# A change to a kernel

A Trainium2 kernel in raw Bass. Each change is traced through the code before it is run; then its result is given, and at the end why.

## The inputs

From the reference program:

~~~python
kernel_name = 'mk_vit_tower_cls_d2_tok_img768_r4_ea8677'
~~~

The reference program's inputs, by name, type and shape:

~~~text
x: float32 [32, 3, 96, 96]
cls_tok: float32 [1, 1, 192]
L0_tok_W: float32 [768, 192]
L0_tok_b: float32 [192]
L0_tok_positions: float32 [1, 192, 14, 14]
L0_tok_cls_embedding: float32 [1, 1, 192]
L0_attn_A_w1: float32 [192, 384]
L0_attn_A_b1: float32 [384]
L0_attn_A_w2: float32 [384, 16]
L0_attn_A_b2: float32 [16]
L0_attn_B_w1: float32 [192, 384]
L0_attn_B_b1: float32 [384]
L0_attn_B_w2: float32 [384, 16]
L0_attn_B_b2: float32 [16]
L0_attn_C_w1: float32 [192, 384]
L0_attn_C_b1: float32 [384]
L0_attn_C_w2: float32 [384, 16]
L0_attn_C_b2: float32 [16]
L0_attn_d_w1: float32 [192, 192]
L0_attn_d_b1: float32 [192]
L0_attn_d_w2: float32 [192, 192]
L0_attn_d_b2: float32 [192]
L0_attn_D_param: float32 [192]
L0_attn_log_dt: float32 [192]
L0_ffn_Wr: float32 [8, 192]
L0_ffn_Wi: float32 [8, 768, 192]
L0_ffn_bi: float32 [8, 768]
L0_ffn_Wo: float32 [8, 192, 768]
L0_ffn_bo: float32 [8, 192]
L1_attn_down_W: float32 [192, 96]
L1_attn_down_b: float32 [96]
L1_attn_up_W: float32 [96, 192]
L1_attn_up_b: float32 [192]
L1_attn_f_in_W: float32 [96, 384]
L1_attn_f_conv_w: float32 [192, 4]
L1_attn_f_conv_b: float32 [192]
L1_attn_f_xproj_W: float32 [192, 56]
L1_attn_f_dt_W: float32 [24, 192]
L1_attn_f_dt_b: float32 [192]
L1_attn_f_A_log: float32 [192, 16]
L1_attn_f_D: float32 [192]
L1_attn_f_out_W: float32 [192, 96]
L1_attn_f_ln_g: float32 [96]
L1_attn_f_ln_b: float32 [96]
L1_attn_b_in_W: float32 [96, 384]
L1_attn_b_conv_w: float32 [192, 4]
L1_attn_b_conv_b: float32 [192]
L1_attn_b_xproj_W: float32 [192, 56]
L1_attn_b_dt_W: float32 [24, 192]
L1_attn_b_dt_b: float32 [192]
L1_attn_b_A_log: float32 [192, 16]
L1_attn_b_D: float32 [192]
L1_attn_b_out_W: float32 [192, 96]
L1_attn_b_ln_g: float32 [96]
L1_attn_b_ln_b: float32 [96]
L1_ffn_router_w: float32 [8, 192]
L1_ffn_router_b: float32 [8]
L1_ffn_expert_w: float32 [8, 192, 192]
L1_ffn_expert_b: float32 [8, 192]
~~~

## The kernel

This version passes the check below. Parts that the changes do not touch are left out, as marked.

~~~python
import numpy as np
import concourse.bass as bass
from concourse import mybir
from contextlib import ExitStack
BATCH, SEQ, D = 32, 38, 192
GROUPS = 4
IMG = BATCH // GROUPS
T = IMG * SEQ
HALF = T // 2
GRID = 6
NP = GRID * GRID
KP, PDIM = 6, 128
DM, DR = 128, 64
PK = T + HALF
NSEQ = PK // SEQ
NS = 16
NC = 2
STEPS = NS // NC
FB = 128 // NS
QB = 2
# ... lines 21 to 27 stand in the diff
BN, RANK = 96, 24
TILES, TW = 3, 102
STARTS = (0, 101, 202)
EPS = 1e-5
A_MIN, A_MAX = 1e-13, 3e22
RESTART = 1e16
PAIRS = GROUPS * TILES * TW * 2
CAP_BLOCKS = -(-GROUPS * TILES * TW // 128)
BLOCKS = (PAIRS + EXPERTS * 127) // 128
assert BLOCKS % 3 == 0
SCATTERS = 16 * (2 * TILES + 1)
M_CHAIN = 17
NBLK = 128
def _layout(widths):
    at, out = 0, {}
    for name, width in widths:
        out[name] = (at, width)
        at += width
    return out, at
PAD = DM + DR + 2 * DR
W128A = [
    ("tok_W", KP * D), ("posm", NP), ("posr", NP), ("tok_b", 2), ("cls_m", 2), ("cls_r", 2),
    ("log_dt", 2), ("sign", 1), ("fAlog", FEAT_BLOCKS), ("bAlog", FEAT_BLOCKS),
    ("m1_w", 1344), ("m1_b", 11), ("m2_w0", 6 * NBLK), ("m2_w1", 3 * NBLK), ("m2_b", 2),
    ("d_b2", 2), ("D0", 2),
]
W128 = [
    ("ident", 128), ("gsum", 128 + MAIN_BLOCKS - 1), ("gsumr", 128 + DR + REST_BLOCKS - 1), ("d_w2", PAD), ("rank", EXPERTS),
    ("r_w", EXPERTS), ("eoff", EXPERTS), ("blk", CAP_BLOCKS), ("below", EXPERTS * EXPERTS), ("bid", BLOCKS), ("tri", TW),
    ("down", BN), ("down_b", 1), ("up", D), ("up_b", 2),
# ... lines 58 to 62 left out
W128 += [("er_w", EXPERTS), ("er_b", 1), ("ew", EXPERTS * D), ("eb", D)]
# ... lines 64 to 72 left out
    def __init__(self, sem, per_group, start=0):
        self.sem, self.per_group, self.start = sem, per_group, start
    def after(self, g, k):
        return g * self.per_group + (self.start + k)
def later(signal):
    return Signal(signal.sem, signal.per_group, GROUPS * signal.per_group)
class Stage:
    pass
def vit_tower(nc, x_p, c128a, c64a, c128, c64, sel_d, ex_m, ex_r, ex_b, out_m, out_r):
    fp32, bf16, i32, u32 = mybir.dt.float32, mybir.dt.bfloat16, mybir.dt.int32, mybir.dt.uint32
    ALU, ACT, AX = mybir.AluOpType, mybir.ActivationFunctionType, mybir.AxisListType
    with ExitStack() as ctx:
# ... lines 85 to 109 left out
        def cm(name, a=0, b=None, p=128, p0=0):
            buf, (at, width) = (CMA, ATA[name]) if name in ATA else (CM, AT[name])
            return buf[p0:p, at + a:at + (width if b is None else b)]
# ... lines 113 to 119 left out
        P, M, Q = Stage(), Stage(), Stage()
# ... lines 121 to 123 left out
        def residual_buffers(s, name):
            s.Hm, s.HrK = sb(name + "_Hm", [128, T]), sb(name + "_Hr", [128, T])
            s.Xm, s.XrK = sb(name + "_Xm", [128, T]), sb(name + "_Xr", [128, T])
            s.Hr, s.Xr = s.HrK[0:DR, :], s.XrK[0:DR, :]
# ... lines 128 to 167 left out
        Om = sb("Om", [128, T])
        Or = sb("Or", [DR, T])
        dAK, BBK = (sb(x, [128, SLOTS * QB * T]) for x in ("dA", "BB"))
# ... lines 171 to 184 left out
        dAq, BBq = (x[:, :].rearrange("p (a b t) -> p a b t", a=SLOTS, b=QB) for x in (dAK, BBK))
# ... lines 186 to 210 left out
        L.Hm, L.Hr, L.HrK, L.XrK, L.SQrK = P.Hm, P.Hr, P.HrK, M.XrK, P.SQrK
        HBm, HBr = HID[:, 0, :], HID[0:DR, 1, :]
        PS = ctx.enter_context(nc.psum_tensor("PS", [128, 8, 512], fp32))
# ... lines 214 to 221 left out
        h_md = nc.dram_tensor("h_md", [GROUPS, DM, T], fp32, kind="Internal").ap()
        h_rd = nc.dram_tensor("h_rd", [GROUPS, DR, T], fp32, kind="Internal").ap()
        keep_d = nc.dram_tensor("keep_d", [GROUPS, TW, TILES * (2 * EXPERTS + 4)], fp32, kind="Internal").ap()
# ... lines 225 to 234 left out
        stored, out_free = sig("stored", 32), sig("out_free", 1)
# ... lines 236 to 242 left out
        def gate_signals(s, n):
            s.logits_mm, s.logits_ready, s.logits_T = sig(n + "_logits_mm", 1), sig(n + "_logits_ready", 1), sig(n + "_logits_T", 1)
            s.gap_ready, s.ratio_ready = sig(n + "_gap_ready", 1), sig(n + "_ratio_ready", 1)
            s.acc_started, s.back_T = sig(n + "_acc_started", 1), sig(n + "_back_T", 1)
# ... lines 247 to 258 left out
        Q.gates_ready, Q.gates_T, Q.gates_T_ready, Q.bias_mm = (sig("q_" + x, 1) for x in ("gates_ready", "gates_T", "gates_T_ready", "bias_mm"))
        scan_signals(P, "p", 1)
        Q.w_ready = sig("q_w_ready", 2)
        rows_written = sig("rows_written", 2 * 96)
        landed = [sig(f"landed{i}", 2 * 32 * QSTEPS // SLOTS) for i in range(SLOTS)]
        b_times_w, decay_ready = sig("b_times_w", 2 * QSTEPS), sig("decay_ready", 2 * QSTEPS)
        q_scanned, q_product, q_summed = (sig(x, 2 * QSTEPS) for x in ("q_scanned", "q_product", "q_summed"))
        bc_mm, bc_copied, y_taken = sig("bc_mm", 4), sig("bc_copied", 4), sig("y_taken", 2)
        P.residual, M.residual, Q.residual = sig("p_residual", 1), sig("m_residual", 1), sig("q_residual", 1)
        P.chain, M.chain, Q.chain = sig("p_chain", 6), sig("m_chain", M_CHAIN), sig("q_chain", 19)
# ... lines 269 to 275 left out
        t_mm, xt_copied, wide_mm, gelu_ready = sig("t_mm", 1), sig("xt_copied", 1), sig("wide_mm", 2), sig("gelu_ready", 2)
        narrow_mm, y_copied = sig("narrow_mm", 1), sig("y_copied", 1)
        rows_ready, rows_chain, mixed = sig("rows_ready", 1), sig("rows_chain", 3), sig("mixed", TILES)
        final = Signal(sem("final"), 1, start=1)
        tok_mm = sig("tok_mm", 2)
        hid_mm, hid_ready = sig("hid_mm", 11), sig("hid_ready", 11)
        abs_ready = sig("abs_ready", 1)
        delta_mm, delta_ready, packed_x = sig("delta_mm", 1), sig("delta_ready", 1), sig("packed_x", 1)
        a_bc = sig("a_bc", STEPS)
        ap_ready, b_times_a = sig("ap_ready", STEPS), sig("b_times_a", STEPS)
        lin_mm, lin_acc = sig("lin_mm", TILES * EXPERTS // 2), sig("lin_acc", TILES * EXPERTS)
        shift_ready, shift_exp = sig("shift_ready", 1), sig("shift_exp", 1)
        bott_mm, bott_ready = sig("bott_mm", 1), sig("bott_ready", 1)
        in_mm, in_copied, conv_ready, u_ready = sig("in_mm", 2), sig("in_copied", 2), sig("conv_ready", 2), sig("u_ready", 2)
        dt24_mm, dt24_ready, dt_mm, dt_raw = sig("dt24_mm", 2), sig("dt24_ready", 2), sig("dt_mm", 2), sig("dt_raw", 2)
        abs_dt, exp_dt, log_dt_ready = sig("abs_dt", 2), sig("exp_dt", 2), sig("log_dt_ready", 2)
        y_gated, out_mm, out_copied = sig("y_gated", 2), sig("out_mm", 2), sig("out_copied", 2)
        bn_mean, bn_centred, bn_squares, bn_var = sig("bn_mean", 2), sig("bn_centred", 2), sig("bn_squares", 2), sig("bn_var", 2)
        bn_log, bn_rstd, bn_done = sig("bn_log", 2), sig("bn_rstd", 2), sig("bn_done", 2)
        y_sum, up_proj = sig("y_sum", 1), sig("up_proj", 1)
        block = ctx.enter_context(nc.Block())
        TURN_BANK, OUT_BANK, WIDE_BANK = 0, 1, 2
        HALF_FT = FT // 2
        def seqs(ap):
            return ap.rearrange("p (s t) -> p s t", t=SEQ)
        PARTS = [(slice(0, 128), slice(0, T), slice(0, T), slice(0, DM)),
                 (slice(0, DR), slice(T, PK), slice(0, HALF), slice(DM, D)),
                 (slice(DR, 128), slice(T, PK), slice(HALF, T), slice(DM, D))]
        MAIN_REST = (slice(0, T), slice(T, PK))
# ... lines 305 to 311 stand in the diff
        def over_blocks(eng, body):
            for p in range(3):
                body(0, p)
            with eng.Fori(1, BLOCKS // 3 - 1) as i:
                for p in range(3):
                    body(i, p)
            for p in range(3):
                body(BLOCKS // 3 - 1, p)
        def second_pass(eng, part_a, part_b):
# ... lines 321 to 327 stand in the diff
            part_b(GROUPS - 1, GROUPS - 2, None)
            part_a(None, GROUPS - 1)
            part_b(None, GROUPS - 1, None)
        def landings(k, c):
            return k * (QSTEPS // SLOTS) + c // SLOTS + 1
        def follower(i, p):
            return (i, p + 1) if p < 2 else (i + 1, 0)
        def previous(i, p):
            return (i, p - 1) if p else (i - 1, 2)
        def is_end(b):
            return isinstance(b, int) and b == BLOCKS - 1
        def early(b, n):
            return isinstance(b, int) and b < n
        def is_first(g):
            return isinstance(g, int) and g == 0
        def is_last(g):
            return isinstance(g, int) and g == GROUPS - 1
        @block.sync
        def _(sp):
            sp.dma_start(xp[:, :, :], x_p[0, :, :, :]).then_inc(s_x, 16)
            sp.dma_start(CMA, c128a[:, :]).then_inc(s_const[0], 16)
            sp.dma_start(CRA[0:DR, :], c64a[:, :]).then_inc(s_const[0], 16)
            for i in range(3):
                a, b = SEG128[i], SEG128[i + 1]
                sp.dma_start(CM[:, a:b], c128[:, a:b]).then_inc(s_const[i], 16)
                a, b = SEG64[i], SEG64[i + 1]
                sp.dma_start(CR[0:DR, a:b], c64[:, a:b]).then_inc(s_const[i], 16)
            sp.wait_ge(prep_pool, 2)
            zeros = slots_d.rearrange("(p j r) n -> p j (r n)", p=128, j=8)
            for j in range(8):
                sp.dma_start(zeros[:, j, :], ZERO).then_inc(s_zero, 16)
            def first(s, p, m):
                if m is not None:
                    sp.wait_ge(scan_out.sem, scan_out.after(m, 1))
                    sp.dma_start(h_md[bass.ds(m, 1), :, :].rearrange("g p t -> p (g t)"), M.Hm[:, :]).then_inc(h_stored.sem, 16)
                    sp.dma_start(h_rd[bass.ds(m, 1), :, :].rearrange("g p t -> p (g t)"), M.Hr[:, :]).then_inc(h_stored.sem, 16)
                if p is not None and not is_last(p):
                    sp.wait_ge(tok_mm.sem, tok_mm.after(p, 2))
# ... lines 366 to 372 stand in the diff
            first(None, None, GROUPS - 1)
            sp.wait_ge(table_ready, 1)
            sp.wait_ge(s_zero, 128)
            sp.wait_ge(scattered.sem, scattered.after(GROUPS, 0))
            def load_block(i, p):
                b = 3 * i + p
                place = sp.value_load(tab_rows[0:1, bass.ds(b, 1)], min_val=0, max_val=EXPERTS * CAP_BLOCKS - 1)
                expert = sp.value_load(tab_expert[0:1, bass.ds(b, 1)], min_val=0, max_val=EXPERTS - 1)
                if not early(b, 3):
                    sp.wait_ge(t_mm.sem, t_mm.after(b - 3, 1))
                sp.dma_start(XB[:, p, :], slots_d.rearrange("(a r) n -> a r n", r=128)[bass.ds(place, 1), :, :].rearrange("a r n -> r (a n)")).then_inc(s_block[p], 16)
                if not early(b, 3):
                    sp.wait_ge(narrow_mm.sem, narrow_mm.after(b - 3, 1))
                sp.dma_start(WX[:, p, :], ex_m[bass.ds(expert, 1), :, :].rearrange("e p n -> p (e n)")).then_inc(s_weights[p], 16)
                sp.dma_start(WXR[DR:128, p, :], ex_r[bass.ds(expert, 1), :, :].rearrange("e p n -> p (e n)")).then_inc(s_weights[p], 16)
                sp.dma_start(WXB[0:1, p, :], ex_b[bass.ds(expert, 1), :, :].rearrange("e p n -> p (e n)")).then_inc(s_weights[p], 16)
            over_blocks(sp, load_block)
            def load_keep(g):
                sp.dma_start(KEEP[:, :, :].rearrange("p t n -> p (t n)"), keep_d[bass.ds(g, 1), :, :].rearrange("g p n -> p (g n)")).then_inc(keep_loaded.sem, 16)
            def load_h(g):
                sp.dma_start(M.Hm[:, :], h_md[bass.ds(g, 1), :, :].rearrange("g p t -> p (g t)")).then_inc(h_loaded.sem, 16)
                sp.dma_start(M.Hr[:, :], h_rd[bass.ds(g, 1), :, :].rearrange("g p t -> p (g t)")).then_inc(h_loaded.sem, 16)
            load_keep(0)
            sp.wait_ge(h_stored.sem, h_stored.after(GROUPS, 0))
            load_h(0)
            def load_next(g):
                sp.wait_ge(mixed.sem, mixed.after(g, TILES))
                load_keep(g + 1)
                sp.wait_ge(M.residual.sem, M.residual.after(g, 1))
                load_h(g + 1)
            def store(g):
                sp.wait_ge(final.sem, final.after(g, 1))
                sp.dma_start(out_m[bass.ds(g, 1), :, :].rearrange("g p t -> p (g t)"), Om[:, :]).then_inc(stored.sem, 16)
                sp.dma_start(out_r[bass.ds(g, 1), :, :].rearrange("g p t -> p (g t)"), Or[:, :]).then_inc(stored.sem, 16)
            def store_end(g):
                sp.wait_ge(stored.sem, stored.after(g, 32))
                sp.sem_inc(out_free.sem, 1)
# ... lines 410 to 416 left out
            def read_rows(g, k, c):
                n, slot = k * QSTEPS + c, c % SLOTS
                if n >= SLOTS or not is_first(g):
                    sp.wait_ge(q_scanned.sem, q_scanned.after(g, n - SLOTS + 1))
# ... lines 421 to 428 left out
            for g in range(GROUPS):
                write_rows(g, 0)
                for c in range(QSTEPS):
# ... lines 432 to 437 left out
                for c in range(QSTEPS):
                    read_rows(g, 1, c)
                if g + 2 < GROUPS:
                    load_next(g + 1)
            for g in range(GROUPS - 2, GROUPS):
# ... lines 443 to 445 left out
        def _(pool):
            pool.sem_inc(out_free.sem, 1)
            nc.gpsimd.memset(ones_d[:, :], 1.0 / D)
            nc.gpsimd.memset(ones_bn[:, :], 1.0 / BN)
            pool.sem_inc(final.sem, 1)
# ... lines 451 to 511 left out
            def product_step(g, k, c):
                n = k * QSTEPS + c
# ... lines 514 to 520 left out
            def part_a(g, tail):
                if g is not None:
                    for c in range(QSTEPS):
                        product_step(g, 0, c)
                        h = HOOKS.get(c)
                        if not is_last(g):
# ... lines 527 to 531 left out
            def part_b(g, tail, nxt):
                if g is not None:
                    for c in range(QSTEPS):
# ... lines 535 to 537 left out
        def _(act):
# ... lines 539 to 591 left out
            def inputs(g, k):
                s = DIRS[k]
                act.wait_ge(conv_ready.sem, conv_ready.after(g, k + 1))
                nc.scalar.activation(s.UP[:, :], s.CV, ACT.Silu)
                nc.scalar.activation(s.URr[:, 0:HALF], s.CV[0:DR, T:PK], ACT.Silu)
                nc.scalar.activation(s.URr[:, HALF:T], s.CV[DR:128, T:PK], ACT.Silu).then_inc(u_ready.sem, 1)
            def projected(g, k):
                act.wait_ge(dt24_mm.sem, dt24_mm.after(g, k + 1))
                nc.scalar.activation(DT24, PS[0:RANK, Z_BANK[k], 0:T], ACT.Copy).then_inc(dt24_ready.sem, 1)
                act.wait_ge(bc_mm.sem, bc_mm.after(g, 2 * k + 1))
                nc.scalar.activation(DIRS[k].Bw, PS[:, X_BANK, 0:T], ACT.Copy).then_inc(bc_copied.sem, 1)
            def raw_steps(g, k):
                d = "fb"[k]
                act.wait_ge(bc_mm.sem, bc_mm.after(g, 2 * k + 2))
                nc.scalar.activation(DIRS[k].Cw, PS[:, X_BANK, 0:T], ACT.Copy).then_inc(bc_copied.sem, 1)
                act.wait_ge(dt_mm.sem, dt_mm.after(g, k + 1))
                for h, cols in enumerate(MAIN_REST):
                    last = nc.scalar.activation(DIRS[k].DL[:, cols], PS[:, Z_BANK[k], cols], ACT.Identity, bias=cm(d + "dtb", h, h + 1))
                last.then_inc(dt_raw.sem, 1)
            def softplus(g, k):
                s = DIRS[k]
                act.wait_ge(abs_dt.sem, abs_dt.after(g, k + 1))
                nc.scalar.activation(s.OM[:, :], s.TM[:, :], ACT.Exp, scale=-1.0).then_inc(exp_dt.sem, 1)
                act.wait_ge(exp_dt.sem, exp_dt.after(g, k + 1))
                nc.scalar.activation(LZ, s.OM[:, :], ACT.Ln, bias=1.0).then_inc(log_dt_ready.sem, 1)
            def q_decay(g, k, c):
                slot = c % SLOTS
                act.wait_ge(landed[slot].sem, landed[slot].after(g, 32 * landings(k, c)))
                for i in range(QB):
# ... lines 621 to 626 stand in the diff
                    act.wait_ge(b_times_a.sem, b_times_a.after(g, c - 1))
                    act.wait_ge(ap_ready.sem, ap_ready.after(g, c - 1))
                for h, cols in enumerate(MAIN_REST):
                    last = nc.scalar.activation(dA[:, c % 2, :, cols], PS[:, A_BANK:A_BANK + NC, cols], ACT.Exp,
                                                scale=neg_dt0[:, h:h + 1])
                last.then_inc(P.da_ready.sem, 1)
            def output(g, k):
                act.wait_ge(out_mm.sem, out_mm.after(g, k + 1))
                nc.scalar.activation(DIRS[k].YT, PS[0:BN, AFTER_BANK[k], 0:T], ACT.Copy).then_inc(out_copied.sem, 1)
            def output_rstd(g, k):
                act.wait_ge(bn_centred.sem, bn_centred.after(g, k + 1))
                nc.scalar.activation(Q.SQm[0:BN, :], Q.Cm[0:BN, :], ACT.Square).then_inc(bn_squares.sem, 1)
                act.wait_ge(bn_var.sem, bn_var.after(g, k + 1))
                power(Q, BN, PS[0:BN, AFTER_BANK[k], 0:T], bn_log, bn_rstd, g, k + 1)
            def first(s, p, m):
                if s is not None:
                    p_decay(s, 0)
                for c in range(STEPS):
                    if c == 2:
                        both_rstd(p, m)
                    if s is not None and c + 1 < STEPS:
                        p_decay(s, c + 1)
                    if c == 1:
                        if m is not None:
                            squares(M, m, 0)
                        if p is not None:
                            squares(P, p, 0)
                    if c == 3:
                        if m is not None:
# ... lines 656 to 678 left out
                        act.wait_ge(P.set_mm.sem, P.set_mm.after(p, 1))
                        nc.scalar.activation(P.V[:, :], PS[:, 7, 0:T], ACT.Identity, bias=cm("m2_b", 0, 1)).then_inc(P.set_copied.sem, 1)
                        hidden(p, 9, 11)
                if p is not None:
                    if s is not None:
                        act.wait_ge(P.c_bc.sem, P.c_bc.after(s, STEPS))
                    act.wait_ge(abs_ready.sem, abs_ready.after(p, 1))
                    nc.scalar.activation(P.S3[:, 0, :], P.V[:, :], ACT.Copy).then_inc(P.set_copied.sem, 1)
                    act.wait_ge(P.set_ready.sem, P.set_ready.after(p, 1))
                    copy_set(P, p, 1, 1, 4, cm("m2_b", 1, 2))
                    nc.scalar.activation(P.UP[:, 0:T], P.Xm[:, :], ACT.Copy)
                    nc.scalar.activation(P.UP[0:DR, T:PK], P.Xr[:, 0:HALF], ACT.Copy)
                    nc.scalar.activation(P.UP[DR:128, T:PK], P.Xr[:, HALF:T], ACT.Copy).then_inc(packed_x.sem, 1)
                    act.wait_ge(delta_mm.sem, delta_mm.after(p, 1))
                    if s is not None:
                        act.wait_ge(ap_ready.sem, ap_ready.after(s, STEPS))
                    nc.scalar.activation(P.DL[:, 0:T], PS[:, 7, 0:T], ACT.Sigmoid, bias=cm("d_b2", 0, 1))
                    nc.scalar.activation(P.DL[:, T:PK], PS[:, 7, T:PK], ACT.Sigmoid, bias=cm("d_b2", 1, 2)).then_inc(delta_ready.sem, 1)
            first_pass(act, first)
            def gelus(i, p):
                b = 3 * i + p
                if not early(b, 3):
                    act.wait_ge(narrow_mm.sem, narrow_mm.after(b - 3, 1))
                for h in range(2):
                    act.wait_ge(wide_mm.sem, wide_mm.after(b, h + 1))
                    for j in range(HALF_FT):
                        f = h * HALF_FT + j
                        last = nc.scalar.activation(HX[:, p, f, :], PS[:, WIDE_BANK + 2 * p + h, j * 128:(j + 1) * 128], ACT.Gelu,
                                                    bias=WX[:, p, FFN + FT * D + f:FFN + FT * D + f + 1])
# ... lines 708 to 719 stand in the diff
                        in_copies(g, 1)
                    if tail is not None:
                        if c == 0:
                            output(tail, 1)
                        if c == 1:
                            output_rstd(tail, 1)
                        if c == 4:
                            squares(Q, tail, 0)
                            rstd(Q, tail, 0, 5)
                        if c == 6:
                            logits(Q, tail, 5, cm("er_b", p=EXPERTS))
                        if c == 7:
                            ratio(Q, tail)
                            act.wait_ge(shift_ready.sem, shift_ready.after(tail, 1))
                            nc.scalar.activation(Q.gate[0:TW, 7], Q.gate[0:TW, 6], ACT.Exp).then_inc(shift_exp.sem, 1)
                    if g is not None:
                        if c == 1:
                            inputs(g, 1)
                        if c == 2:
                            projected(g, 1)
                        if c == 3:
                            raw_steps(g, 1)
# ... lines 742 to 754 stand in the diff
                            if tail is not None:
                                act.wait_ge(Q.residual.sem, Q.residual.after(tail, 1))
                            nc.scalar.activation(HBm, L.Hm[:, :], ACT.Copy)
                            nc.scalar.activation(HBr, L.Hr[:, :], ACT.Copy).then_inc(hb_copied.sem, 1)
                        if c == 1:
                            output_rstd(g, 0)
                    if nxt is not None:
                        if c == 2:
                            squares(L, nxt, 0)
                            rstd(L, nxt, 0, 5)
                        if c == 3:
                            act.wait_ge(bott_mm.sem, bott_mm.after(nxt, 1))
                            nc.scalar.activation(HB[:, :], PS[0:BN, 5, 0:T], ACT.Identity, bias=cm("down_b", p=BN)).then_inc(bott_ready.sem, 1)
                            in_copies(nxt, 0)
                        if c == 4:
                            inputs(nxt, 0)
                            projected(nxt, 0)
                        if c == 5:
                            raw_steps(nxt, 0)
                        if c == 6:
                            softplus(nxt, 0)
            act.wait_ge(s_const[2], 32)
            second_pass(act, part_a, part_b)
        @block.vector
        def _(dve):
            for part in (CRA[DR:128, :], CR[DR:128, :], P.HrK[DR:128, :], P.XrK[DR:128, :], P.SQrK[DR:128, :], HIDrK[DR:128, :],
                         M.HrK[DR:128, :], M.XrK[DR:128, :], Q.SQrK[DR:128, :], M.LWK[:, :], M.gateK[:, :], M.ACCK[:, :],
                         Q.HrK[DR:128, :], Q.XrK[DR:128, :], Q.LWK[:, :], Q.gateK[:, :], Q.ACCK[:, :],
                         XT[0:DR, :, 1, :], WXB[:, :, :], ones_row[:, :]):
# ... lines 784 to 798 left out
            def centre(s, src, g, li, bank):
                dve.wait_ge(s.ln_mean.sem, s.ln_mean.after(g, li + 1))
                nc.vector.tensor_tensor(s.Cm[:, :], src.Hm[:, :], PS[:, bank, 0:T], ALU.subtract).then_inc(s.ln_centred.sem, 1)
                nc.vector.tensor_tensor(s.Cr[:, :], src.Hr[:, :], PS[0:DR, bank, 0:T], ALU.subtract).then_inc(s.ln_centred.sem, 1)
# ... lines 803 to 871 left out
            def gates_rows(s, g, bank):
                dve.wait_ge(s.gates_T.sem, s.gates_T.after(g, 1))
                nc.vector.tensor_copy(s.LW, PS[0:EXPERTS, bank, 0:T]).then_inc(s.gates_T_ready.sem, 1)
            def start_sum(s, g, bank01, bank2):
                dve.wait_ge(s.bias_mm.sem, s.bias_mm.after(g, 1))
                nc.vector.tensor_copy(s.ACC[0:TW, 0:2, :], PS[0:TW, bank01, 0:2 * D].rearrange("p (t n) -> p t n", n=D))
                nc.vector.tensor_copy(s.ACC[0:TW, 2, :], PS[0:TW, bank2, 0:D]).then_inc(s.acc_started.sem, 1)
                dve.wait_ge(s.acc_started.sem, s.acc_started.after(g, 1))
# ... lines 880 to 899 left out
            def b_product(g, k, c):
                slot = c % SLOTS
# ... lines 902 to 906 left out
            def direction_step(g, k, c):
                n, slot, back = k * QSTEPS + c, c % SLOTS, k == 1
                if c == 0:
                    b_product(g, k, 0)
                if c + 1 < QSTEPS:
# ... lines 912 to 918 left out
            def tokens(g):
                for k in range(2):
                    Hs, rows, pos, cls, bank = ((P.Hm, 128, posb_m, "cls_m", 7), (P.Hr, DR, posb_r, "cls_r", 4))[k]
# ... lines 922 to 929 left out
            def first_scan_input(g):
# ... lines 931 to 936 left out
                for rows, cols, toks, feats in PARTS:
                    x, h, D0 = (P.Xm, P.Hm, cm("D0", 0, 1)) if feats.start == 0 else (P.Xr, P.Hr, cm("D0", 1, 2, p=DR))
# ... lines 939 to 941 left out
            def first_scan_output(g, before):
# ... lines 943 to 946 left out
                for rows, cols, toks, feats in PARTS:
                    h = M.Hm if feats.start == 0 else M.Hr
# ... lines 949 to 988 left out
            def gated_output(g, k):
                d, s = "fb"[k], DIRS[k]
                dve.wait_ge(q_summed.sem, q_summed.after(g, (k + 1) * QSTEPS))
# ... lines 992 to 1060 left out
            dve.wait_ge(slots_ready.sem, slots_ready.after(GROUPS, 0))
# ... lines 1062 to 1105 left out
                rows_links[0] += 1
                ins.then_inc(rows_chain.sem, 1)
                dve.wait_ge(rows_chain.sem, rows_chain.after(g, rows_links[0]))
            def find_rows(g):
                rows_links[0] = 0
                (L, q, oh1, oh2, L2, w), _ = gate_views(M)
                dve.wait_ge(keep_loaded.sem, keep_loaded.after(g, 16))
                db = delta.unsqueeze(1).broadcast_to([TW, TILES, EXPERTS])
                nc.vector.tensor_tensor(q, oh1, db, ALU.mult)
                rows_link(g, nc.vector.tensor_tensor(L, oh2, db, ALU.mult))
                nc.vector.tensor_reduce(L2[:, :, 0], q, AX.X, ALU.add)
                rows_link(g, nc.vector.tensor_reduce(L2[:, :, 1], L, AX.X, ALU.add))
                rows_link(g, nc.vector.tensor_tensor(w[:, :, 0:2], L2[:, :, 0:2], KEEP[:, :, 2 * EXPERTS + 2:2 * EXPERTS + 4], ALU.add))
                nc.vector.tensor_copy(slot_u[:, :, :], w[:, :, 0:2]).then_inc(rows_ready.sem, 1)
            find_rows(0)
            def combine(g):
                dve.wait_ge(gathered.sem, gathered.after(g, 16 * 2 * TILES))
                for t in range(TILES):
                    last = nc.vector.tensor_scalar(M.ACC[0:TW, t, :], GA[:, t, 0, :], KEEP[:, t, 2 * EXPERTS:2 * EXPERTS + 1], None, ALU.mult)
                last.then_inc(M.acc_started.sem, 1)
                dve.wait_ge(M.acc_started.sem, M.acc_started.after(g, 1))
                for t in range(TILES):
                    nc.vector.scalar_tensor_tensor(M.ACC[0:TW, t, :], GA[:, t, 1, :], KEEP[:, t, 2 * EXPERTS + 1:2 * EXPERTS + 2],
                                                   M.ACC[0:TW, t, :], ALU.mult, ALU.add).then_inc(mixed.sem, 1)
            def second_mixture(g, u):
                t, j = u // 4, u % 4
                dve.wait_ge(lin_mm.sem, lin_mm.after(g, u + 1))
                for e in (2 * j, 2 * j + 1):
                    nc.vector.scalar_tensor_tensor(Q.ACC[0:TW, t, :], PS[0:TW, (4, 7)[u % 2], (e % 2) * D:(e % 2 + 1) * D],
# ... lines 1135 to 1146 stand in the diff
                            output_centre(tail, 1)
                        if c == 2:
                            output_norm(tail, 1)
                            dve.wait_ge(bn_done.sem, bn_done.after(tail, 2))
                            nc.vector.tensor_tensor(YS[:, 0, :], YS[:, 0, :], YS[:, 1, :], ALU.add).then_inc(y_sum.sem, 1)
                        if c == 4:
                            centre(Q, Q, tail, 0, 5)
                        if c == 7:
                            links[Q] = 0
                            gates_top(Q, tail, 4)
                    if g is not None:
                        if c == 4:
                            size_of_steps(g, 1)
                        if c == 6:
                            steps(g, 1)
                        if c == 1:
                            if tail is not None:
                                dve.wait_ge(out_mm.sem, out_mm.after(tail, 2))
                            convolve(g, 1)
                        if c == 2 and not is_last(g):
                            find_rows(g + 1)
                    if tail is not None:
                        if c == 3:
                            dve.wait_ge(up_proj.sem, up_proj.after(tail, 1))
                            nc.vector.scalar_tensor_tensor(Q.Hm[:, :], PS[:, 5, 0:T], cm("up_b", 0, 1), HBm, ALU.add, ALU.add)
                            nc.vector.scalar_tensor_tensor(Q.Hr[:, :], PS[0:DR, 4, 0:T], cm("up_b", 1, 2, p=DR), HBr, ALU.add, ALU.add).then_inc(Q.residual.sem, 1)
                            dve.wait_ge(Q.residual.sem, Q.residual.after(tail, 1))
                        if c == 5:
                            scale(Q, tail, 0)
# ... lines 1176 to 1189 stand in the diff
                    if tail is not None and c == 0:
                        start_sum(Q, tail, 5, 4)
                    if nxt is not None:
                        if c == 0:
                            combine(nxt)
                        if c == 1:
                            dve.wait_ge(M.back_T.sem, M.back_T.after(nxt, 1))
                            dve.wait_ge(h_loaded.sem, h_loaded.after(nxt, 32))
                            if g is not None:
                                dve.wait_ge(hb_copied.sem, hb_copied.after(g, 1))
                            nc.vector.tensor_tensor(L.Hm[:, :], M.Hm[:, :], PS[:, 5, 0:T], ALU.add)
                            nc.vector.tensor_tensor(L.Hr[:, :], M.Hr[:, :], PS[0:DR, 6, 0:T], ALU.add).then_inc(M.residual.sem, 1)
                            dve.wait_ge(M.residual.sem, M.residual.after(nxt, 1))
                        if c == 2:
                            centre(L, L, nxt, 0, 5)
                        if c == 3:
                            scale(L, nxt, 0)
                        if c == 4:
                            if g is not None:
                                dve.wait_ge(out_mm.sem, out_mm.after(g, 1))
                            convolve(nxt, 0)
                        if c == 6:
                            size_of_steps(nxt, 0)
                        if c == 7:
                            steps(nxt, 0)
                    if g is not None:
                        if c == 1:
                            output_centre(g, 0)
                        if c == 2:
# ... lines 1219 to 1230 stand in the diff
            pe.wait_ge(prep_pool, 1)
            pe.wait_ge(blank, BLANKS + 1)
            pe.wait_ge(sel_ready, 2)
            def mm(out, lhsT, rhs, first, last):
                return nc.tensor.matmul(out, lhsT, rhs, start=first, stop=last)
            def both(out, s, wm, wr):
                mm(out, wm, s.Xm[:, :], True, False)
                return mm(out, wr, s.XrK[:, :], False, True)
            def mean(s, src, g, li, bank):
                mm(PS[:, bank, 0:T], ones_d[:, :], src.Hm[:, :], True, False)
                mm(PS[:, bank, 0:T], ones_d[:, :], src.HrK[:, :], False, True).then_inc(s.ln_mean.sem, 1)
            def variance(s, g, li, bank):
                pe.wait_ge(s.ln_squares.sem, s.ln_squares.after(g, 2 * li + 2))
                mm(PS[:, bank, 0:T], ones_d[:, :], s.SQm, True, False)
                mm(PS[:, bank, 0:T], ones_d[:, :], s.SQrK[:, :], False, True).then_inc(s.ln_var.sem, 1)
            def hidden(g, first, last):
                for j in range(first, last):
                    a, b = j * 128, j * 128 + 128
                    if HIDDEN_BEFORE[j] is not None:
                        pe.wait_ge(hid_ready.sem, hid_ready.after(g, HIDDEN_BEFORE[j] + 1))
                    wr = cr("m1_w", a, b)
                    both(PS[:, HIDDEN_BANKS[j], 0:T], P, cm("m1_w", a, b), wr).then_inc(hid_mm.sem, 1)
            def broadcast(s, bank, buf, state):
                for i in range(NC):
                    mm(PS[:, bank + i, 0:T], SEL[:, state + i:state + i + 1].broadcast_to([128, 128]), s.S3[:, buf, 0:T], True, True)
                for i in range(NC):
                    for rows, cols, toks, _ in PARTS[1:]:
                        last = mm(PS[rows, bank + i, cols], SEL[:, state + i:state + i + 1].broadcast_to([128, DR]), s.S3[:, buf, toks], True, True)
                return last
# ... lines 1260 to 1286 left out
            def biases(s, g, bank01, bank2, bias):
                pe.wait_ge(s.gates_T_ready.sem, s.gates_T_ready.after(g, 1))
                for t, a in enumerate(STARTS):
                    out = PS[0:TW, bank01, t * D:(t + 1) * D] if t < 2 else PS[0:TW, bank2, 0:D]
                    last = mm(out, s.LWK[:, a:a + TW], bias, True, True)
                last.then_inc(s.bias_mm.sem, 1)
            def back(s, g, bank_m, bank_r):
# ... lines 1294 to 1297 left out
                last.then_inc(s.back_T.sem, 1)
# ... lines 1299 to 1329 left out
            def sum_step(g, k, c):
                n = k * QSTEPS + c
# ... lines 1332 to 1503 left out
            def second_mixture(g, beside, u):
                t, j, bank = u // 4, u % 4, (4, 7)[u % 2]
                if u == 0:
                    pe.wait_ge(Q.acc_started.sem, Q.acc_started.after(g, 1))
                elif u == 1:
                    if beside is not None:
                        pe.wait_ge(bn_log.sem, bn_log.after(beside, 1))
                elif u >= 2:
# ... lines 1512 to 1515 left out
            def part_a(g, tail):
# ... lines 1517 to 1519 left out
                if tail is not None:
                    pe.wait_ge(final.sem, final.after(tail, 0))
                if g is not None:
                    project_half(1, 1).then_inc(in_mm.sem, 1)
                if tail is not None:
                    sum_step(tail, 1, QSTEPS - 1)
                for n in range(QSTEPS):
                    c = HOOKS.get(n)
                    if tail is not None:
                        if c == 0:
                            direction_out(tail, 1)
                        if c == 4:
                            variance(Q, tail, 0, 5)
                        if c == 6:
                            logits(Q, tail, 5, cm("er_w", 0, 128), cr("er_w", 0, 128))
                    if g is not None and c == 2:
                        project_states(g, 1)
                    if g is not None and n:
                        sum_step(g, 0, n - 1)
                    if tail is not None:
                        if c == 1:
                            direction_var(tail, 1)
                        if c == 2:
                            pe.wait_ge(y_sum.sem, y_sum.after(tail, 1))
                            mm(PS[:, 5, 0:T], cm("up", 0, DM, p=BN), YS[:, 0, :], True, True)
                            mm(PS[:, 4, 0:T], cm("up", DM, DM + 128, p=BN), YS[:, 0, :], True, True).then_inc(up_proj.sem, 1)
                        if c == 3:
                            pe.wait_ge(Q.residual.sem, Q.residual.after(tail, 1))
                            mean(Q, Q, tail, 0, 5)
                        if c == 6:
                            logits_T(Q, tail, 4)
                    if g is not None and c == 2:
                        project_steps(g, 1)
                if tail is not None:
                    gates_T(Q, tail, 5)
# ... lines 1555 to 1566 stand in the diff
                    if tail is not None and c is not None and 2 <= c < STEPS - 1:
                        second_mixture(tail, g, 2 * c - 2)
                    if g is not None and n:
                        sum_step(g, 1, n - 1)
                    if g is not None and c == 1:
# ... lines 1572 to 1577 stand in the diff
                            pe.wait_ge(M.residual.sem, M.residual.after(nxt, 1))
                            mean(L, L, nxt, 0, 5)
                        if c == 2:
                            variance(L, nxt, 0, 5)
                        if c == 3:
                            pe.wait_ge(L.ln_x.sem, L.ln_x.after(nxt, 1))
                            both(PS[0:BN, 5, 0:T], L, cm("down"), cr("down")).then_inc(bott_mm.sem, 1)
                            pe.wait_ge(bott_ready.sem, bott_ready.after(nxt, 1))
                            if g is not None:
                                pe.wait_ge(bc_copied.sem, bc_copied.after(g, 4))
                            project_half(0, 0)
                            project_half(0, 1).then_inc(in_mm.sem, 1)
                    if tail is not None:
                        if c == 0:
                            second_mixture(tail, g, 0)
                        if c == 1:
                            second_mixture(tail, g, 1)
                        if c is not None and 2 <= c < STEPS - 1:
                            second_mixture(tail, g, 2 * c - 1)
                    if nxt is not None and c == 4:
                        project_states(nxt, 0)
                if tail is not None:
                    pe.wait_ge(lin_acc.sem, lin_acc.after(tail, TILES * EXPERTS))
                    back(Q, tail, 7, 4)
            second_pass(pe, part_a, part_b)
def _rows(a):
    a = np.asarray(a)
    return a.reshape(a.shape[0], -1)
def _main_rest(v):
    v = np.asarray(v).reshape(D, -1)
# ... lines 1608 to 1619 left out
def _arrays(inp):
    I = {k: np.asarray(v) for k, v in inp.items()}
    x = I["x"].reshape(GROUPS, IMG, 3, GRID, 16, GRID, 16).transpose(0, 2, 4, 6, 1, 3, 5)
    x_p = np.ascontiguousarray(x.reshape(GROUPS, KP, 128, IMG * NP).transpose(0, 2, 1, 3))
# ... lines 1624 to 1699 left out
        for h, tail in enumerate(("", "_r")):
# ... lines 1701 to 1714 left out
    put("eb", I["L1_ffn_expert_b"])
# ... lines 1716 to 1718 left out
def kernel(**inputs):
# ... lines 1720 to 1724 left out
    out_m = nc.dram_tensor("out_m", (GROUPS, DM, T), mybir.dt.float32, kind="ExternalOutput").ap()
    out_r = nc.dram_tensor("out_r", (GROUPS, DR, T), mybir.dt.float32, kind="ExternalOutput").ap()
    vit_tower(nc, *args, out_m, out_r)
    got = run_bass_kernel_spmd(nc, [arrays], core_ids=[0]).results[0]
    both = np.concatenate([got["out_m"], got["out_r"]], axis=1).reshape(GROUPS, D, IMG, SEQ)
    return np.ascontiguousarray(both.transpose(0, 2, 3, 1).reshape(BATCH, SEQ, D))
~~~

## The check

Each version is built for the chip and then run in the instruction-level simulator with its race detector on. The run must end, and the outputs must be finite and agree with the reference within bounds. A version can fail by a data race, a semaphore race, a deadlock, NaN or inf, wrong values, a read of memory that it has not written, or a refusal by the build. The simulator fills memory that was never written with NaN and refuses most reads of bytes that still belong to an earlier tile.

## Change 1, to the kernel above

~~~diff
--- before.py
+++ after.py
@@ -21,7 +21,7 @@
 MAIN_BLOCKS, FEAT_BLOCKS = DM // FB, D // FB
 REST_BLOCKS = FEAT_BLOCKS - MAIN_BLOCKS
 QSTEPS = FEAT_BLOCKS // QB
-SLOTS = 4
+SLOTS, AHEAD = 4, 2
 HOOKS = {0: 0, 1: 1, 2: 2, 3: 3, 5: 4, 6: 5, 7: 6, 8: 7}
 EXPERTS, FFN = 8, 768
 FT = FFN // 128
@@ -305,7 +305,7 @@
         def first_pass(eng, body):
             body(None, 0, None)
             body(0, 1, None)
-            with eng.Fori(1, GROUPS - 1) as i:
+            for i in range(1, GROUPS - 1):
                 body(i, i + 1, i - 1)
             body(GROUPS - 1, None, GROUPS - 2)
             body(None, None, GROUPS - 1)
@@ -321,7 +321,7 @@
             part_b(None, None, 0)
             part_a(0, None)
             part_b(0, None, 1)
-            with eng.Fori(1, GROUPS - 1) as g:
+            for g in range(1, GROUPS - 1):
                 part_a(g, g - 1)
                 part_b(g, g - 1, g + 1)
             part_a(GROUPS - 1, GROUPS - 2)
@@ -366,7 +366,7 @@
                     sp.dma_start(xp[:, :, :], x_p[bass.ds(p + 1, 1), :, :, :].rearrange("g p k t -> p (g k) t")).then_inc(s_x, 16)
             first(None, 0, None)
             first(0, 1, None)
-            with sp.Fori(1, GROUPS - 2) as i:
+            for i in range(1, GROUPS - 2):
                 first(i, i + 1, i - 1)
             first(GROUPS - 2, GROUPS - 1, GROUPS - 3)
             first(GROUPS - 1, None, GROUPS - 2)
@@ -621,6 +621,13 @@
                     j = k * FEAT_BLOCKS + c * QB + i
                     last = nc.scalar.activation(dAq[:, slot, i, :], dAq[:, slot, i, :], ACT.Exp, scale=negA[:, j:j + 1])
                 last.then_inc(decay_ready.sem, 1)
+            def decay_ahead(g, k, c):
+                if c < QSTEPS:
+                    q_decay(g, k, c)
+                elif k == 0:
+                    q_decay(g, 1, c - QSTEPS)
+                elif not is_last(g):
+                    q_decay(g + 1, 0, c - QSTEPS)
             def p_decay(g, c):
                 act.wait_ge(a_bc.sem, a_bc.after(g, c + 1))
                 if c >= 2:
@@ -708,12 +715,10 @@
                     last.then_inc(gelu_ready.sem, 1)
             over_blocks(act, gelus)
             def part_a(g, tail):
-                if g is not None:
-                    q_decay(g, 0, 0)
                 for n in range(QSTEPS):
                     c = HOOKS.get(n)
-                    if g is not None and n + 1 < QSTEPS:
-                        q_decay(g, 0, n + 1)
+                    if g is not None:
+                        decay_ahead(g, 0, n + AHEAD)
                     if g is not None and c == 0:
                         if tail is not None:
                             act.wait_ge(y_gated.sem, y_gated.after(tail, 2))
@@ -742,13 +747,13 @@
                         if c == 5:
                             softplus(g, 1)
             def part_b(g, tail, nxt):
-                if g is not None:
-                    q_decay(g, 1, 0)
                 for n in range(QSTEPS):
                     c = HOOKS.get(n)
                     if g is not None:
-                        if n + 1 < QSTEPS:
-                            q_decay(g, 1, n + 1)
+                        decay_ahead(g, 1, n + AHEAD)
+                    elif nxt is not None and n + AHEAD >= QSTEPS:
+                        q_decay(nxt, 0, n + AHEAD - QSTEPS)
+                    if g is not None:
                         if c == 0:
                             output(g, 0)
                             act.wait_ge(M.residual.sem, M.residual.after(g, 1))
@@ -1135,12 +1140,20 @@
                                                    Q.gate[0:TW, 5, t, e:e + 1], Q.ACC[0:TW, t, :],
                                                    ALU.mult, ALU.add).then_inc(lin_acc.sem, 1)
                     dve.wait_ge(lin_acc.sem, lin_acc.after(g, t * EXPERTS + e + 1))
+            def add_mixture(g):
+                dve.wait_ge(Q.back_T.sem, Q.back_T.after(g, 1))
+                dve.wait_ge(out_free.sem, out_free.after(g, 1))
+                nc.vector.tensor_tensor(Om[:, :], Q.Hm[:, :], PS[:, 7, 0:T], ALU.add)
+                nc.vector.tensor_tensor(Or[:, :], Q.Hr[:, :], PS[0:DR, 4, 0:T], ALU.add).then_inc(final.sem, 1)
+                dve.wait_ge(final.sem, final.after(g, 1))
             def part_a(g, tail):
                 for n in range(QSTEPS):
                     c = HOOKS.get(n)
                     if g is not None:
                         direction_step(g, 0, n)
                     if tail is not None and n == 0:
+                        if tail:
+                            add_mixture(tail - 1)
                         gated_output(tail, 1)
                     if tail is not None:
                         if c == 1:
@@ -1176,14 +1189,15 @@
                         if c == 7:
                             gates_weights(Q, tail)
                             assert links[Q] == Q.chain.per_group, ("Q", links[Q])
-                if tail is not None:
-                    gates_rows(Q, tail, 5)
             def part_b(g, tail, nxt):
                 for n in range(QSTEPS):
                     c = HOOKS.get(n)
                     if g is not None:
                         direction_step(g, 1, n)
-                        if n == 0:
+                    if n == 0:
+                        if tail is not None:
+                            gates_rows(Q, tail, 5)
+                        if g is not None:
                             gated_output(g, 0)
                     if tail is not None and c is not None and c >= 2:
                         second_mixture(tail, 2 * c - 4)
@@ -1219,12 +1233,8 @@
                             output_norm(g, 0)
                     if tail is not None and c is not None and c >= 2:
                         second_mixture(tail, 2 * c - 3)
-                if tail is not None:
-                    dve.wait_ge(Q.back_T.sem, Q.back_T.after(tail, 1))
-                    dve.wait_ge(out_free.sem, out_free.after(tail, 1))
-                    nc.vector.tensor_tensor(Om[:, :], Q.Hm[:, :], PS[:, 7, 0:T], ALU.add)
-                    nc.vector.tensor_tensor(Or[:, :], Q.Hr[:, :], PS[0:DR, 4, 0:T], ALU.add).then_inc(final.sem, 1)
-                    dve.wait_ge(final.sem, final.after(tail, 1))
+                if is_last(tail):
+                    add_mixture(tail)
             second_pass(dve, part_a, part_b)
         @block.tensor
         def _(pe):
@@ -1555,12 +1565,12 @@
             def part_b(g, tail, nxt):
                 if g is not None:
                     sum_step(g, 0, QSTEPS - 1)
-                if tail is not None:
-                    biases(Q, tail, 5, 4, cm("eb"))
                 for n in range(QSTEPS):
                     c = HOOKS.get(n)
                     if g is not None:
                         if c == 0:
+                            if tail is not None:
+                                biases(Q, tail, 5, 4, cm("eb"))
                             direction_out(g, 0)
                     if nxt is not None and c == 5:
                         project_steps(nxt, 0)
@@ -1572,6 +1582,8 @@
                         direction_var(g, 0)
                     if nxt is not None:
                         if c == 0:
+                            if tail is not None:
+                                pe.wait_ge(Q.acc_started.sem, Q.acc_started.after(tail, 1))
                             pe.wait_ge(mixed.sem, mixed.after(nxt, TILES))
                             back(M, nxt, 5, 6)
                         if c == 1:
~~~

### Trace

1. Hunks in diff order.
- Constants: `AHEAD = 2` is added beside `SLOTS = 4`.
- `first_pass`, `second_pass` and the sync queue's first loop: `Fori` becomes a Python `range`, so g, tail, p and m are ints.
- Scalar: `decay_ahead` is added. The two q_decay lead-ins go, and decays are issued two steps ahead, across part and group ends (dAq slots, `landed`, `decay_ready`).
- Vector `add_mixture`: the Om/Or sum (banks 7 and 4, `final`, `out_free`, `Q.back_T`) moves from the end of part_b to part_a n == 0 of the next trip, and stays at the end of part_b for the last tail.
- Vector `gates_rows` (bank 5, `gates_T_ready`) moves from the end of part_a to part_b n == 0, after direction_step.
- Tensor: `biases` (banks 5 and 4, `bias_mm`) moves from the head of part_b into the loop, under `if g is not None` and `if c == 0`.
- Tensor: a wait on `Q.acc_started` is added before `back(M, nxt, 5, 6)`.

2. Sizes and trips. IMG = 8, T = 304, FB = 8, FEAT_BLOCKS = 24, QSTEPS = 12, SLOTS = 4. HOOKS maps n = 0, 1, 2, 3, 5, 6, 7, 8 to c = 0..7. GROUPS = 4. The second pass runs b(-,-,0), a(0,-), b(0,-,1), a(1,0), b(1,0,2), a(2,1), b(2,1,3), a(3,2), b(3,2,-), a(-,3), b(-,3,-).

3. Unrolled loops. `range(1, GROUPS - 1)` gives 1 and 2; `range(1, GROUPS - 2)` gives 1. The following calls use 3, or 2 and 3, so no group is skipped or doubled. Indices such as `bass.ds(g, 1)` receive ints as they already do for the peeled trips. `is_first` and `is_last` test ints, and trips 1 and 2 are neither. No change of count results.

4. Are all decays issued exactly once? In b(-,-,0), n = 10 and 11 give q_decay(0,0,0) and (0,0,1). In a(0,-), n = 0..9 give c = 2..11 of k = 0, and n = 10, 11 give (0,1,0) and (0,1,1). In b(0,-,1), n = 0..9 give k = 1 steps 2..11, and n = 10, 11 give (1,0,0) and (1,0,1). At g = 3 in b(3,2,-), `elif not is_last(g)` stops the last two. Each group therefore has 24 decays, in order, and `decay_ready` per group 2 * QSTEPS = 24 is met. `landed` is compared with g times its per-group count plus 32 * landings, a value keyed to the step and not to when it is issued.

5. Can the earlier decay wait on something later on its own queue? q_decay(g,1,0) is issued in part_a at n = 10. The rows for k = 1 need `steps(g, 1)` on the vector queue at c == 6, n = 7, and scalar's `softplus(g, 1)` at c == 5, n = 6, which precedes n = 10. The vector queue reaches n = 7 with decays up to step 7, issued by scalar at n = 5. For (g+1,0,0) in part_b at n = 10, the producer is `steps(nxt, 0)` at n = 8 and softplus is at n = 7; decays up to 8 were issued at n = 6. read_rows holds the load of step n until `q_scanned` reaches n - 3, so two steps ahead fits in four slots. The bodies of write_rows and part of read_rows are left out. From the printed lines there is no cycle here.

6. Could the earlier decay overwrite a slot still in use? It works in place on dAq[:, slot], after `landed[slot]`. The load into that slot waits for `q_scanned` of the step four earlier. That line orders the overwrite after the scan, so two steps of lead do not reach live data.

7. `add_mixture(tail - 1)`, middle trip a(2,1). `if tail:` with tail = 1 calls add_mixture(0). With tail 0, in a(1,0), nothing is due. a(3,2) gives add_mixture(1), a(-,3) gives add_mixture(2), and b(-,3,-) ends with add_mixture(3). So each group is covered. Tensor waits at the head of part_a for `final.after(tail, 0)`: `final` has start = 1, so tail = 1 needs value 2, which is the pool's initial 1 plus add_mixture(0). That comes after direction_step(2,0,0) on vector, whose decay was issued in the preceding part_b. Banks 7 and 4 were filled by `back(Q, tail, 7, 4)` at the end of b(1,0,2), ahead of the tensor wait. `Q.Hm` is rewritten only at c == 3 of the same part_a, later on vector and after add_mixture's own wait on `final`. direction_step's body and the place of `store` in the sync loop are partly left out.

8. `gates_rows` in part_b at n == 0: it waits `gates_T`, posted by tensor's `gates_T(Q, tail, 5)` at the end of part_a. It is under `if tail is not None`, outside the g test, so b(-,3,-) still runs it. `start_sum(Q, tail, 5, 4)` follows at c == 0, also outside the g test.

9. The added `Q.acc_started` wait before `back(M, nxt, 5, 6)`: M's transposes write bank 5, which start_sum reads for tail. In b(1,0,2), `biases` is issued at c == 0 before the back call, vector's start_sum(0) copies banks 5 and 4 and posts `acc_started`, then back runs. Vector reaches start_sum without needing back, since `combine(nxt)` follows start_sum. This wait is satisfiable.

10. `biases` in its new place. The lines are `if g is not None:` / `if c == 0:` / `if tail is not None:` / `biases(Q, tail, 5, 4, cm("eb"))`. Which trips reach it? b(1,0,2) gives tail 0, b(2,1,3) gives tail 1, b(3,2,-) gives tail 2. In b(-,3,-), g is None, so the call for tail 3 is never emitted. Does another printed line emit it? The removed head-of-part_b call was outside the g test and served that trip; the rest of part_b is printed and holds no other call. So `Q.bias_mm` gets 3 increments.

11. Who waits for the fourth? On vector in b(-,3,-): n = 0, c = 0, tail = 3, `start_sum(Q, 3, 5, 4)` executes `dve.wait_ge(s.bias_mm.sem, s.bias_mm.after(g, 1))`. `sig("q_bias_mm", 1)` has per_group 1, so the threshold is 3 * 1 + 1 = 4 against a final value of 3. Vector stops there before posting `acc_started` for group 3. Tensor in the same call reaches `second_mixture(tail, g, 0)` at c == 0, and u == 0 waits `Q.acc_started.after(3, 1)`. Tensor and vector both stop, `final` never reaches group 3's value, and the sync queue's `store(3)` cannot start. No printed line outside `biases` posts the semaphore.

12. Ranking. The missing `biases` of the last tail is met on every schedule, in the closing part_b. The moved decays, gates_rows and add_mixture showed no fault in printed lines, though several neighbours are left out. A race earlier in the run remains possible but unsupported. The forecast is a hang: vector waits for `q_bias_mm` at 4 and tensor waits for vector.

Verdict before the run: it deadlocks (chance of passing: 3 in 100).

### Result

The version deadlocked.

~~~text
DeadlockException: Deadlock detected!
simulate(): machine quiescent with 42 timeline(s) still parked — deadlock:
  core 0 I-5207: parked on SemWait { wait: SyncWait { sync_type: semaphore, id: 159, ant_name: Some("q_bias_mm"), wait_mode: sem_ge_imm, wait_value: Some(4), wait_reg: None }, receive_overhead_ns: 7 }
  core 0 I-7546: parked on SemWait { wait: SyncWait { sync_type: semaphore, id: 154, ant_name: Some("q_acc_started"), wait_mode: sem_ge_imm, wait_value: Some(4), wait_reg: None }, receive_overhead_ns: 29 }
[cut]
~~~

## Trying a fix

Steps 10 and 11 found this. I-5207, parked on `q_bias_mm` at 4, is vector's wait in `start_sum` for tail 3; I-7546, on `q_acc_started` at 4, fits tensor's `second_mixture`. The repair must issue `biases` at n == 0 whenever a tail exists, independent of g.

~~~diff
--- before.py
+++ after.py
@@ -1568,8 +1568,8 @@
                 for n in range(QSTEPS):
                     c = HOOKS.get(n)
+                    if c == 0 and tail is not None:
+                        biases(Q, tail, 5, 4, cm("eb"))
                     if g is not None:
                         if c == 0:
-                            if tail is not None:
-                                biases(Q, tail, 5, 4, cm("eb"))
                             direction_out(g, 0)
                     if nxt is not None and c == 5:
~~~

With the call outside the g test, tail 3 gets its `biases`, `q_bias_mm` reaches 4, and `start_sum` then posts the fourth `acc_started`. In trips with g the order on the tensor queue is unchanged. `gates_rows` already runs for tail 3, so the wait inside `biases` can be met. The closing `second_mixture`, `back` and `store` had not run to their end, and a race could still show from left-out lines; both seem unlikely. Chance of passing: 88 in 100.

The patched version passed the check.

The run confirms that the closing trip completes in the simulator, with no second fault behind the hang; the patched version was not run on a chip. The patch cures the fault and keeps the rest of the change; its only added wait is the one inside `biases`, which returns in the closing call. The try's "must issue `biases` at n == 0" is too strict: the old place, at the head of `part_b` before the loop and also outside the g test, would serve as well.

## Why change 1 failed

A wait for at least a count needs that many increments issued somewhere, in the prologue and epilogue calls as well as in the middle ones. The rule comes from the code. Before the change, the call at the head of `part_b` stood under `if tail is not None:` alone, so the closing call with g None emitted it too.

A chip would be expected to hang too (not run); the Trainium skill's page on debugging hangs lists an unsatisfiable set of semaphore waits among the usual causes.

The trace in hindsight. The forecast was right, by the real cause. Steps 10 and 11 decided it: the list of trips that reach `biases`, then the count of increments against the last threshold. Recounted and holding: QSTEPS = 24 / 2 = 12, 24 decays per group, `final` at 2 for tail 1, `q_bias_mm` at 3.

Steps 5 and 7 leaned on left-out lines (row writes and reads, the body of `direction_step`, the place of `store`). The patched version keeps the moved decays, `gates_rows`, `add_mixture` and the added `acc_started` wait, and it passed, so their doubts are settled for the simulator only.

To carry over. When a call that increments a semaphore moves under another condition in a software-pipelined loop, list the prologue and epilogue calls with their None arguments and count increments against the last group's wait on the other queue.
